# A change to a kernel

A Trainium2 kernel in raw Bass. Each change is traced through the code before it is run; then its result is given, and at the end why.

## The kernel

This version passes the check below.

~~~python
from contextlib import ExitStack
from itertools import product
import numpy as np
import concourse.bass as bass
from concourse import mybir
F32 = mybir.dt.float32
F32R = mybir.dt.float32r
I32 = mybir.dt.int32
ALU = mybir.AluOpType
ACT = mybir.ActivationFunctionType
P = 128
FIELDS = 26
VECS = FIELDS + 1
SLOT = 32
PER_MM = P // SLOT
QS = P // PER_MM
TILES_PER_CHUNK = 2
FGROUP = 4
LOOKED_UP = [2, 3, 7, 9, 10, 18]
GROUPS = [[0, 4, 8, 12], [1, 6, 11, 16], [5, 13, 21], [14, 20, 26], [15, 17, 19], [22, 23, 24, 25]]
GATHERED = [f for group in GROUPS for f in group if f < FIELDS]
assert sorted(GATHERED + LOOKED_UP) == list(range(FIELDS))
BANK = 512
PAIRS = FIELDS * VECS // 2
FIRST_PAIR = [f * (f - 1) // 2 for f in range(VECS)]
GRAM_M = P - SLOT + FIELDS
GRAM_Q = 8
def dlrm_tower(nc, x, ids, lookup_ids, tables, w1, b1, w2, b2, w3, y):
    B, D = x.shape
    T = B // P
    CHUNKS = T // TILES_PER_CHUNK
    H1, H2 = w1.shape[1], w2.shape[1]
    M1, M2 = H1 // P, H2 // P
    NCOL = TILES_PER_CHUNK * P
    SQ = TILES_PER_CHUNK * QS
    PAIR_CHUNKS = [(c, min(P, PAIRS - c)) for c in range(0, PAIRS, P)]
    K1 = len(PAIR_CHUNKS) + 1
    ROWS = tables[LOOKED_UP[0]].shape[0]
    KT = -(-ROWS // P)
    KP = ROWS // KT
    assert all(tables[f].shape[0] == ROWS == KT * KP for f in LOOKED_UP)
    NL = len(LOOKED_UP)
    ONEHOTS = NL // 2
    assert NL == 2 * ONEHOTS
    x_v = x.rearrange("(p t) d -> p t d", t=T)
    ids_v = ids.rearrange("(p t) f -> p t f", t=T)
    y_v = y.rearrange("(p t) o -> p (t o)", t=T)
    with ExitStack() as ctx:
        def sb(name, shape, dt=F32):
            return ctx.enter_context(nc.sbuf_tensor(name, shape, dt))
        def ps(name, shape):
            return ctx.enter_context(nc.psum_tensor(name, shape, F32))
        def sem(name):
            return ctx.enter_context(nc.semaphore(name))
        idx = [sb(f"idx{s}", [P, FIELDS], I32) for s in range(2)]
        rows = [sb(f"rows{s}", [P, len(GATHERED) + 1, D]) for s in range(2)]
        place = {f: n for n, f in enumerate(GATHERED + [FIELDS])}
        vecs = sb("vecs", [P, TILES_PER_CHUNK, QS, PER_MM, SLOT])
        staged = [sb(f"staged{b}", [P, KT * D]) for b in range(2)]
        table_hi = sb("table_hi", [KP, NL, KT, D], F32R)
        table_lo = sb("table_lo", [KP, NL, KT, D], F32R)
        row_no_i = sb("row_no_i", [KP, KT], I32)
        row_no = sb("row_no", [KP, KT])
        ids_bc = [sb(f"ids_bc{h}", [KP, ONEHOTS, NCOL], I32) for h in range(2)]
        onehot = sb("onehot", [KP, ONEHOTS, KT, NCOL], F32R)
        gram = sb("gram", [P, FIELDS, TILES_PER_CHUNK, QS])
        inter = sb("inter", [P, TILES_PER_CHUNK, FIRST_PAIR[-1] + SLOT])
        pairs_hi = sb("pairs_hi", [P, len(PAIR_CHUNKS), NCOL], F32R)
        pairs_lo = sb("pairs_lo", [P, len(PAIR_CHUNKS), NCOL], F32R)
        dense_next = sb("dense_next", [P, NCOL])
        dense_hi = sb("dense_hi", [P, NCOL], F32R)
        dense_lo = sb("dense_lo", [P, NCOL], F32R)
        hid1 = [sb(f"hid1_{b}", [P, NCOL]) for b in range(2)]
        hid1_hi = sb("hid1_hi", [P, M1, NCOL], F32R)
        hid1_lo = sb("hid1_lo", [P, M1, NCOL], F32R)
        hid2 = sb("hid2", [P, M2, NCOL])
        w1_hi = sb("w1_hi", [P, K1, H1], F32R)
        w1_lo = sb("w1_lo", [P, K1, H1], F32R)
        w2_hi = sb("w2_hi", [P, M1, H2], F32R)
        w2_lo = sb("w2_lo", [P, M1, H2], F32R)
        w3_sb = sb("w3_sb", [P, M2])
        b1_sb = sb("b1_sb", [P, M1])
        b2_sb = sb("b2_sb", [P, M2])
        y_sb = sb("y_sb", [P, T])
        ident = sb("ident", [P, P])
        tr_ps = [ps(f"tr_ps{b}", [P, FGROUP, P]) for b in range(2)]
        gram_ps = [ps(f"gram_ps{b}", [P, 2, BANK]) for b in range(2)]
        tower_ps = [ps(f"tower_ps{b}", [P, BANK]) for b in range(2)]
        weights_loaded = sem("weights_loaded")
        staged_loaded = [sem(f"staged_loaded{b}") for b in range(2)]
        staged_hi = sem("staged_hi")
        staged_split = sem("staged_split")
        hi_ready = sem("hi_ready")
        hid1_split = sem("hid1_split")
        row_no_done = sem("row_no_done")
        row_no_ready = sem("row_no_ready")
        ids_bc_loaded = [sem(f"ids_bc_loaded{h}") for h in range(2)]
        onehot_ready = [sem(f"onehot_ready{n}") for n in range(ONEHOTS)]
        idx_loaded = [sem(f"idx_loaded{s}") for s in range(2)]
        rows_loaded = [[sem(f"rows_loaded{s}_{g}") for g in range(len(GROUPS))] for s in range(2)]
        dense_loaded = [sem(f"dense_loaded{s}") for s in range(2)]
        ident_zeroed = sem("ident_zeroed")
        ident_ready = sem("ident_ready")
        pads_ready = sem("pads_ready")
        samples_up = [sem(f"samples_up{s}") for s in range(TILES_PER_CHUNK)]
        dense_ready = sem("dense_ready")
        tr_ready = sem("tr_ready")
        tr_evac = sem("tr_evac")
        gram_ready = sem("gram_ready")
        gram_evac = [sem(f"gram_evac{b}") for b in range(2)]
        tower_ready = sem("tower_ready")
        tower_evac = [sem(f"tower_evac{b}") for b in range(2)]
        y_stored = sem("y_stored")
        pool_gate = sem("pool_gate")
        pe_gate = sem("pe_gate")
        NG = len(GROUPS)
        TRS = NL + TILES_PER_CHUNK * NG
        GR = QS // GRAM_Q
        GRS = TILES_PER_CHUNK * GR
        SPLITS = 1 + len(PAIR_CHUNKS)
        def between(a, b):
            out, used = [], 0
            for n, step in enumerate(a):
                out.append(step)
                until = len(b) * (n + 1) // len(a)
                out += b[used:until]
                used = until
            return out + b[used:]
        N_P = len(PAIR_CHUNKS)
        S0, S1, S2, H0, H1 = 18, 4, 10, 20, 24
        def of(chunk, stage, *counts):
            return [(chunk, stage, *at) for at in product(*counts)]
        rows_of = lambda s: of(0, "rows", [s], range(NG))
        grams_of = lambda s: of(0, "gram", [s], range(GR))
        samples_of = lambda s: of(0, "samples", [s], range(1, VECS))
        onehots_of = lambda h: of(1, "onehots", [h], range(ONEHOTS), range(KT))
        before = lambda steps: [(chunk - 1, *step) for chunk, *step in steps]
        lookups = of(1, "lookup", range(NL))
        pairs, layer1s = of(-1, "pairs", range(N_P)), of(-1, "layer1", range(M1))
        layer2s, layer3s = of(-1, "layer2", range(M2)), of(-1, "layer3", range(TILES_PER_CHUNK))
        ROUND = (between(between(before(lookups[ONEHOTS:]), rows_of(0)[:3]) + between(rows_of(0)[3:], pairs[:2]),
                         between(before(onehots_of(1)[H1:]), before(samples_of(1)[S2:])))
                 + between(between(grams_of(0), pairs[2:] + layer1s[:3]), onehots_of(0)[:H0])
                 + between(layer1s[3:] + between(rows_of(1)[:-1], layer2s), onehots_of(0)[H0:] + samples_of(0)[:S0])
                 + rows_of(1)[-1:] + layer3s
                 + between(grams_of(1), samples_of(0)[S0:])
                 + of(0, "dense") + samples_of(1)[:S1]
                 + between(lookups[:ONEHOTS], between(onehots_of(1)[:H1], samples_of(1)[S1:S2])))
        FILL = []
        for n in range(ONEHOTS):
            FILL += of(1, "onehots", [0], [n], range(KT)) + of(1, "split", [n])
        for n in range(ONEHOTS):
            FILL += of(1, "lookup", [n]) + of(1, "onehots", [1], [n], range(KT)) + of(1, "split", [ONEHOTS + n])
        TR_USE = {tuple(at): n for n, at in enumerate(
            [at for ahead in (1, 0) for chunk, *at in ROUND if chunk == ahead and at[0] in ("lookup", "rows")])}
        assert len(TR_USE) == TRS and all(TR_USE["lookup", n] < TR_USE["rows", 0, NG - 1] for n in range(NL))
        AT_P = 0
        AT_1 = AT_P + N_P
        AT_2 = AT_1 + M1
        AT_3 = AT_2 + M2
        USES = AT_3 + 1
        assert USES % 2 == 0 and TRS % 2 == 0 and GRS % 2 == 0
        def chunks_of_w1(c, n):
            return [(w1_hi[0:n, c, :], w1_lo[0:n, c, :], w1[c * P:c * P + n, :])]
        pair_rows = [chunks_of_w1(c, size)[0] for c, (at, size) in enumerate(PAIR_CHUNKS)]
        dense_rows = (w1_hi[:, K1 - 1, :], w1_lo[:, K1 - 1, :], w1[PAIRS:PAIRS + D, :])
        LOADS = [[(table_hi[:, n].rearrange("p k d -> p (k d)"), table_lo[:, n].rearrange("p k d -> p (k d)"),
                   tables[f].rearrange("(p k) d -> p (k d)", k=KT))] for n, f in enumerate(LOOKED_UP)]
        w1_parts = pair_rows + [dense_rows]
        LOADS += [w1_parts[c:c + 2] for c in range(0, K1, 2)]
        LOADS += [[(w2_hi[:, c, :], w2_lo[:, c, :], w2[c * P:(c + 1) * P, :]) for c in range(M1)]]
        def staged_at(load):
            at = 0
            for hi, lo, src in LOADS[load]:
                rows_, cols = src.shape
                yield staged[load % 2][0:rows_, at:at + cols], hi, lo, src
                at += cols
        def staged_count(load):
            return 16 * sum(len(LOADS[n]) for n in range(load % 2, load + 1, 2))
        def gathered(g, chunks):
            return 16 * len([f for f in GROUPS[g] if f < FIELDS]) * chunks
        def transposed(s, chunks):
            return TRS * (chunks - 1) + TR_USE["rows", s, NG - 1] + 1
        def lookup_out(n):
            return tr_ps[TR_USE["lookup", n] % 2][:, 0:TILES_PER_CHUNK, :]
        block = ctx.enter_context(nc.Block())
        @block.sync
        def _(sp):
            def load_ids_bc(h, chunk):
                sp.dma_start(ids_bc[h][:], lookup_ids[h * ONEHOTS:(h + 1) * ONEHOTS, bass.ds(chunk * NCOL, NCOL)]
                             .unsqueeze(0).to_broadcast([KP, ONEHOTS, NCOL])).then_inc(ids_bc_loaded[h], 16)
            def load_next_ids_bc(h, chunk):
                sp.wait_ge(onehot_ready[ONEHOTS - 1], 2 * chunk - 1 + h)
                load_ids_bc(h, chunk)
            def load_idx(s, i):
                t = bass.ds(i * TILES_PER_CHUNK + s, 1)
                sp.dma_start(idx[s][:], ids_v[:, t, :].rearrange("p a f -> p (a f)")).then_inc(idx_loaded[s], 16)
            def load_dense(s, i):
                t = bass.ds(i * TILES_PER_CHUNK + s, 1)
                sp.dma_start(rows[s][:, place[FIELDS], :],
                             x_v[:, t, :].rearrange("p a d -> p (a d)")).then_inc(dense_loaded[s], 16)
            def load_tiles(i):
                for s in range(TILES_PER_CHUNK):
                    sp.wait_ge(tr_ready, transposed(s, i))
                    load_idx(s, i)
                    load_dense(s, i)
            load_idx(0, 0)
            load_ids_bc(0, 0)
            for n in range(len(LOADS)):
                if n >= 2:
                    sp.wait_ge(staged_split, n - 1)
                for dst, _, _, src in staged_at(n):
                    sp.dma_start(dst, src).then_inc(staged_loaded[n % 2], 16)
                if n == 1:
                    for s in range(TILES_PER_CHUNK):
                        if s > 0:
                            load_idx(s, 0)
                        load_dense(s, 0)
                    load_ids_bc(1, 0)
                if n == NL:
                    load_next_ids_bc(0, 1)
            with sp.Fori(1, CHUNKS - 1) as i:
                load_next_ids_bc(1, i)
                load_tiles(i)
                load_next_ids_bc(0, i + 1)
            load_next_ids_bc(1, CHUNKS - 1)
            load_tiles(CHUNKS - 1)
            for b in range(2):
                sp.wait_ge(tower_evac[b], CHUNKS * USES // 2 + 1)
            sp.dma_start(y_v, y_sb[:]).then_inc(y_stored, 16)
            sp.wait_ge(y_stored, 16)
        @block.gpsimd
        def _(pool):
            pool.memset(ident[:], 0.0).then_inc(ident_zeroed, 1)
            pool.wait_ge(ident_zeroed, 1)
            pool.affine_select(out=ident[:], in_=ident[:], compare_op=ALU.not_equal, fill=1.0, base=0,
                               pattern=[[-1, P]], channel_multiplier=1).then_inc(ident_ready, 1)
            pool.iota(row_no_i[:], pattern=[[1, KT]], base=0, channel_multiplier=KT).then_inc(row_no_done, 1)
            def gather_tile(i, s, first=False):
                if not first:
                    pool.wait_ge(tr_ready, transposed(s, i))
                pool.wait_ge(idx_loaded[s], 16 * i + 16)
                pool.sem_inc(pool_gate)
                for g, group in enumerate(GROUPS):
                    for f in group:
                        if f < FIELDS:
                            pool.indirect_dma_start(
                                out=rows[s][:, place[f], :], out_offset=None, in_=tables[f][:, :],
                                in_offset=bass.IndirectOffsetOnAxis(ap=idx[s][:, f:f + 1], axis=0),
                            ).then_inc(rows_loaded[s][g], 16)
            for s in range(TILES_PER_CHUNK):
                gather_tile(0, s, first=True)
            with pool.Fori(1, CHUNKS) as i:
                for s in range(TILES_PER_CHUNK):
                    gather_tile(i, s)
        @block.tensor
        def _(pe):
            pe.wait_ge(ident_ready, 1)
            def look_up(i, n, first=False):
                pe.wait_ge(tr_evac, TRS * i + TR_USE["lookup", n] + 1)
                pe.wait_ge(onehot_ready[n % ONEHOTS], 2 * i + n // ONEHOTS + 1)
                if first:
                    pe.wait_ge(staged_split, n + 1)
                products = [(part, k) for part in (table_hi, table_lo) for k in range(KT)]
                for part, k in products:
                    last = nc.tensor.matmul(lookup_out(n), part[:, n, k, :], onehot[:, n % ONEHOTS, k, :],
                                            start=(part, k) == products[0], stop=(part, k) == products[-1])
                last.then_inc(tr_ready, 1)
            def transpose_rows(i, s, g):
                group = GROUPS[g]
                n = TR_USE["rows", s, g]
                pe.wait_ge(rows_loaded[s][g], gathered(g, i + 1))
                if FIELDS in group:
                    pe.wait_ge(dense_loaded[s], 16 * (i + 1))
                pe.wait_ge(tr_evac, TRS * i + n + 1)
                for k, f in enumerate(group):
                    last = nc.tensor.transpose(tr_ps[n % 2][:, k, :], rows[s][:, place[f], :], ident[:])
                last.then_inc(tr_ready, 1)
            def gram_products(i, s, r):
                if r == 0:
                    pe.wait_ge(tr_evac, transposed(s, i + 1) + 2)
                n = s * GR + r
                pe.wait_ge(gram_evac[n % 2], 2 * (GRS // 2 * i + n // 2 + 1))
                for k in range(GRAM_Q):
                    q = r * GRAM_Q + k
                    o = gram_ps[n % 2][0:GRAM_M, k // 4, (k % 4) * PER_MM * FIELDS:(k % 4 + 1) * PER_MM * FIELDS]
                    last = nc.tensor.matmul(o, vecs[:, s, q, :, :].rearrange("p j f -> p (j f)")[:, 0:GRAM_M],
                                            vecs[:, s, q, :, 1:VECS], start=True, stop=True)
                last.then_inc(gram_ready, 1)
            def tower_bank(i, n):
                pe.wait_ge(tower_evac[n % 2], USES // 2 * i + n // 2 + 1)
                return tower_ps[n % 2]
            def tower_evacuated(i, n):
                for b in range(2):
                    pe.wait_ge(tower_evac[b], USES // 2 * i + (n + 1 - b) // 2 + 1)
            def pairs_up(i, c):
                at, size = PAIR_CHUNKS[c]
                done = next((f - 1 for f in range(1, VECS) if FIRST_PAIR[f] >= at + size), FIELDS)
                for up in samples_up:
                    pe.wait_ge(up, FIELDS * i + done + 1)
                o = tower_bank(i, AT_P + c)
                for s in range(TILES_PER_CHUNK):
                    last = nc.tensor.transpose(o[0:size, s * P:(s + 1) * P], inter[:, s, at:at + size], ident[:])
                last.then_inc(tower_ready, 1)
            def products(out, terms):
                for n, (w, x) in enumerate(terms):
                    last = nc.tensor.matmul(out, w, x, start=n == 0, stop=n == len(terms) - 1)
                last.then_inc(tower_ready, 1)
            def layer1(i, m):
                if m == 0:
                    pe.wait_ge(dense_ready, i + 1)
                    tower_evacuated(i, AT_1)
                o = tower_bank(i, AT_1 + m)
                terms = []
                for c, (at, size) in enumerate(PAIR_CHUNKS + [(PAIRS, D)]):
                    w_hi, w_lo = (w[0:size, c, m * P:(m + 1) * P] for w in (w1_hi, w1_lo))
                    x_hi, x_lo = ((pairs_hi[0:size, c, :], pairs_lo[0:size, c, :]) if at < PAIRS
                                  else (dense_hi[:], dense_lo[:]))
                    terms += [(w_hi, x_hi), (w_hi, x_lo), (w_lo, x_hi)]
                products(o[:, 0:NCOL], terms)
            def layer2(i, m):
                if m == 0:
                    pe.wait_ge(hid1_split, M1 * (i + 1) + 2)
                o = tower_bank(i, AT_2 + m)
                terms = []
                for c in range(M1):
                    w_hi, w_lo = (w[:, c, m * P:(m + 1) * P] for w in (w2_hi, w2_lo))
                    terms += [(w_hi, hid1_hi[:, c, :]), (w_hi, hid1_lo[:, c, :]), (w_lo, hid1_hi[:, c, :])]
                products(o[:, 0:NCOL], terms)
            def layer3(i, s):
                if s == 0:
                    tower_evacuated(i, AT_3)
                o = tower_bank(i, AT_3)
                for c in range(M2):
                    last = nc.tensor.matmul(o[:, s:s + 1], hid2[:, c, s * P:(s + 1) * P], w3_sb[:, c:c + 1],
                                            start=c == 0, stop=c == M2 - 1)
                if s == TILES_PER_CHUNK - 1:
                    last.then_inc(tower_ready, 1)
            stages = {"rows": transpose_rows, "gram": gram_products, "pairs": pairs_up,
                      "layer1": layer1, "layer2": layer2, "layer3": layer3}
            def take_round(i, chunks, first=False, steps=ROUND):
                for chunk, stage, *at in steps:
                    if chunk in chunks:
                        if stage == "lookup":
                            look_up(i + chunk, *at, first)
                        elif stage in stages:
                            stages[stage](i + chunk, *at)
            take_round(-1, [1], first=True, steps=FILL)
            take_round(0, [0, 1], first=True)
            pe.wait_ge(staged_split, len(LOADS))
            pe.wait_ge(weights_loaded, 16 * 3)
            with pe.Fori(1, CHUNKS - 1) as i:
                take_round(i, [-1, 0, 1])
            take_round(CHUNKS - 1, [-1, 0])
            take_round(CHUNKS, [-1])
        def evacuate(eng, copy, quads, relu=None, make_onehots=None, subtract=None):
            act_too = subtract is None
            def split_load(load):
                parts = list(staged_at(load))
                if act_too:
                    eng.wait_ge(staged_loaded[load % 2], staged_count(load))
                    for whole, hi, lo, _ in parts:
                        last = copy(hi, whole)
                    last.then_inc(staged_hi, 1)
                else:
                    eng.wait_ge(staged_hi, load + 1)
                    for whole, hi, lo, _ in parts:
                        last = subtract(lo, whole, hi)
                    last.then_inc(staged_split, 1)
            def evac_lookup(i, n):
                if act_too:
                    eng.wait_ge(tr_ready, TRS * i + TR_USE["lookup", n] + 1)
                    out = vecs[:, :, :, :, LOOKED_UP[n]].rearrange("p s q j -> p s j q")
                    src = lookup_out(n).rearrange("p s (j q) -> p s j q", j=PER_MM)
                    copy(out, src).then_inc(tr_evac, 1)
            def evac_rows(i, s, g):
                if not act_too:
                    return
                group = GROUPS[g]
                n = TR_USE["rows", s, g]
                step = group[1] - group[0]
                eng.wait_ge(tr_ready, TRS * i + n + 1)
                out = vecs[:, s, :, :, group[0]:group[-1] + 1:step].rearrange("p q j f -> p f j q")
                src = tr_ps[n % 2][:, 0:len(group), :].rearrange("p f (j q) -> p f j q", j=PER_MM)
                if group[-1] == FIELDS:
                    copy(dense_next[:, s * P:(s + 1) * P], tr_ps[n % 2][:, len(group) - 1, :])
                copy(out, src).then_inc(tr_evac, 1)
            def evac_gram(i, s, r, first):
                n = s * GR + r
                eng.wait_ge(gram_ready, GRS * i + n + 1)
                if r == 0 and not first:
                    eng.wait_ge(samples_up[s], FIELDS * i + 1)
                for j in quads:
                    quad = slice(j * SLOT, min((j + 1) * SLOT, GRAM_M))
                    src = gram_ps[n % 2][quad, :, 0:4 * PER_MM * FIELDS].rearrange(
                        "p b (k j f) -> p b k j f", k=4, j=PER_MM)[:, :, :, j, :]
                    out = gram[quad, :, s, r * GRAM_Q:(r + 1) * GRAM_Q].rearrange(
                        "p f (b k) -> p b k f", b=2)
                    last = copy(out, src)
                last.then_inc(gram_evac[n % 2], 1)
            def samples(i, s, f):
                if f == 1:
                    for b in range(2):
                        eng.wait_ge(gram_evac[b], 2 * (GRS // 2 * i + (s + 1) * GR // 2 + 1))
                eng.wait_ge(samples_up[s], FIELDS * i + f)
                nc.vector.transpose(inter[:, s, FIRST_PAIR[f]:FIRST_PAIR[f] + SLOT],
                                    gram[:, f - 1, s, :]).then_inc(samples_up[s], 1)
            def keep_dense(i):
                if act_too:
                    eng.wait_ge(tr_evac, TRS * (i + 1) + 2)
                    copy(dense_hi[:], dense_next[:]).then_inc(hi_ready, 1)
                else:
                    eng.wait_ge(hi_ready, SPLITS * i + 1)
                    subtract(dense_lo[:], dense_next[:], dense_hi[:]).then_inc(dense_ready, 1)
            def evac_tower(i, stage, at):
                n = {"pairs": AT_P, "layer1": AT_1, "layer2": AT_2, "layer3": AT_3}[stage] + at
                o = tower_ps[n % 2]
                if stage == "pairs":
                    size = PAIR_CHUNKS[at][1]
                    src = o[0:size, 0:NCOL]
                    hi, lo = (part[0:size, at, :] for part in (pairs_hi, pairs_lo))
                    if act_too:
                        eng.wait_ge(tower_ready, USES * i + n + 1)
                        copy(hi, src).then_inc(hi_ready, 1)
                    else:
                        eng.wait_ge(hi_ready, SPLITS * i + at + 2)
                        subtract(lo, src, hi).then_inc(tower_evac[n % 2], 1)
                    return
                if stage == "layer1":
                    bias = b1_sb[:, at:at + 1]
                    if act_too:
                        eng.wait_ge(tower_ready, USES * i + n + 1)
                        relu(hid1_hi[:, at, :], o[:, 0:NCOL], bias)
                        eng.wait_ge(hid1_split, M1 * i + at + 1)
                        relu(hid1[at % 2][:], o[:, 0:NCOL], bias).then_inc(tower_evac[n % 2], 1)
                    else:
                        eng.wait_ge(tower_evac[n % 2], USES // 2 * i + n // 2 + 2)
                        subtract(hid1_lo[:, at, :], hid1[at % 2][:], hid1_hi[:, at, :]).then_inc(hid1_split, 1)
                    return
                if not act_too:
                    return
                if stage == "layer2":
                    eng.wait_ge(tower_ready, USES * i + n + 1)
                    relu(hid2[:, at, :], o[:, 0:NCOL], b2_sb[:, at:at + 1]).then_inc(tower_evac[n % 2], 1)
                elif at == TILES_PER_CHUNK - 1:
                    eng.wait_ge(tower_ready, USES * i + AT_3 + 1)
                    copy(y_sb[:, bass.ds(i * TILES_PER_CHUNK, TILES_PER_CHUNK)],
                         tower_ps[AT_3 % 2][:, 0:TILES_PER_CHUNK]).then_inc(tower_evac[AT_3 % 2], 1)
            def take_round(i, chunks, first=False, steps=ROUND):
                weights = iter(range(NL, len(LOADS)) if first else [])
                for chunk, stage, *at in steps:
                    if chunk not in chunks:
                        continue
                    if stage == "rows":
                        evac_rows(i, *at)
                    elif stage == "gram":
                        evac_gram(i, *at, first)
                        if (load := next(weights, None)) is not None:
                            split_load(load)
                    elif stage == "split":
                        split_load(*at)
                    elif stage == "dense":
                        keep_dense(i)
                    elif stage == "lookup":
                        evac_lookup(i + chunk, *at)
                    elif stage not in ("samples", "onehots"):
                        evac_tower(i + chunk, stage, *at)
                    elif not act_too:
                        {"samples": samples, "onehots": make_onehots}[stage](i + chunk, *at)
            if act_too:
                for _ in range(2):
                    eng.sem_inc(tr_evac)
                for b in range(2):
                    eng.sem_inc(tower_evac[b])
            else:
                for s in range(TILES_PER_CHUNK):
                    eng.sem_inc(samples_up[s])
                eng.sem_inc(hid1_split)
                eng.sem_inc(hid1_split)
            for b in range(2):
                eng.sem_inc(gram_evac[b])
            take_round(-1, [1], steps=FILL)
            eng.wait_ge(pads_ready, 3)
            eng.wait_ge(weights_loaded, 16 * 3)
            take_round(0, [0, 1], first=True)
            with eng.Fori(1, CHUNKS - 1) as i:
                take_round(i, [-1, 0, 1])
            take_round(CHUNKS - 1, [-1, 0])
            take_round(CHUNKS, [-1])
        @block.vector
        def _(dve):
            def copy(o, a):
                return nc.vector.tensor_copy(o, a)
            for s in range(TILES_PER_CHUNK):
                nc.vector.memset(vecs[:, s, :, :, VECS:SLOT], 0.0).then_inc(pads_ready, 1)
            dve.wait_ge(pads_ready, TILES_PER_CHUNK)
            nc.vector.memset(gram[P - SLOT:P, :, :, :], 0.0).then_inc(pads_ready, 1)
            dve.wait_ge(row_no_done, 1)
            nc.vector.tensor_copy(row_no[:], row_no_i[:]).then_inc(row_no_ready, 1)
            dve.wait_ge(row_no_ready, 1)
            def make_onehots(i, h, o, k):
                if h == 1 and k == 0:
                    dve.wait_ge(tr_ready, TRS * i + TR_USE["lookup", o] + 1)
                if o == 0 and k == 0:
                    dve.wait_ge(ids_bc_loaded[h], 16 * (i + 1))
                made = nc.vector.tensor_scalar(onehot[:, o, k, :], ids_bc[h][:, o, :], row_no[:, k:k + 1], None,
                                               ALU.is_equal)
                if k == KT - 1:
                    made.then_inc(onehot_ready[o], 1)
            def subtract(o, a, b):
                return nc.vector.tensor_tensor(o, a, b.bitcast(F32), ALU.subtract)
            evacuate(dve, copy, [0], make_onehots=make_onehots, subtract=subtract)
        @block.scalar
        def _(act):
            with nc.allow_non_contiguous_dma(reason="biases and W_top3 one value per partition"):
                act.dma_start(w3_sb[:], w3.rearrange("(c p) o -> p (c o)", p=P)).then_inc(weights_loaded, 16)
                act.dma_start(b1_sb[:], b1.rearrange("(c p) -> p c", p=P)).then_inc(weights_loaded, 16)
                act.dma_start(b2_sb[:], b2.rearrange("(c p) -> p c", p=P)).then_inc(weights_loaded, 16)
            def copy(o, a):
                return nc.scalar.activation(o, a, ACT.Copy)
            def relu(o, a, bias):
                return nc.scalar.activation(o, a, ACT.Relu, bias=bias)
            evacuate(act, copy, [1, 2, 3], relu=relu)
def kernel(**inputs):
    import numpy as _np
    import concourse.bacc as _bacc
    from concourse import mybir as _mybir
    from concourse.bass_utils import run_bass_kernel_spmd as _run
    nc = _bacc.Bacc("TRN2", target_bir_lowering=False, num_devices=1)
    arrays, aps = {}, {}
    for name, a in inputs.items():
        a = _np.ascontiguousarray(a)
        arrays[f"in_{name}"] = a
        aps[name] = nc.dram_tensor(f"in_{name}", a.shape, _mybir.dt.from_np(a.dtype), kind="ExternalInput").ap()
    order = _np.ascontiguousarray(inputs["ids"]).reshape(P, -1, FIELDS)[:, :, LOOKED_UP].transpose(2, 1, 0)
    arrays["in_lookup_ids"] = _np.ascontiguousarray(order).reshape(len(LOOKED_UP), -1)
    lookup_ids = nc.dram_tensor("in_lookup_ids", arrays["in_lookup_ids"].shape, _mybir.dt.int32, kind="ExternalInput").ap()
    first_row = [a * FIELDS - a * (a - 1) // 2 for a in range(VECS)]
    rows = [first_row[a] + f - a - 1 for f in range(VECS) for a in range(f)]
    rows += range(PAIRS, PAIRS + P)
    arrays["in_W_top1"] = _np.ascontiguousarray(inputs["W_top1"])[rows]
    y = nc.dram_tensor("out_y", (inputs["ids"].shape[0], 1), _mybir.dt.float32, kind="ExternalOutput").ap()
    dlrm_tower(nc, aps["r_dense_x"], aps["ids"], lookup_ids, [aps[f"tbl_{f}"] for f in range(FIELDS)],
               aps["W_top1"], aps["b_top1"], aps["W_top2"], aps["b_top2"], aps["W_top3"], y)
    return _run(nc, [arrays], core_ids=[0]).results[0]["out_y"]
~~~

## The check

Each version is built for the chip and then run in the instruction-level simulator with its race detector on. The run must end, and the outputs must be finite and agree with the reference within bounds. A version can fail by a data race, a semaphore race, a deadlock, NaN or inf, wrong values, a read of memory that it has not written, or a refusal by the build. The simulator fills memory that was never written with NaN and refuses most reads of bytes that still belong to an earlier tile.

## Change 1, to the kernel above

~~~diff
--- before.py
+++ after.py
@@ -127,7 +127,7 @@
                 used = until
             return out + b[used:]
         N_P = len(PAIR_CHUNKS)
-        S0, S1, S2, H0, H1 = 18, 4, 10, 20, 24
+        S0, S1, S2, S3, H0, H1 = 18, 6, 12, 22, 20, 24
         def of(chunk, stage, *counts):
             return [(chunk, stage, *at) for at in product(*counts)]
         rows_of = lambda s: of(0, "rows", [s], range(NG))
@@ -142,10 +142,14 @@
                          between(before(onehots_of(1)[H1:]), before(samples_of(1)[S2:])))
                  + between(between(grams_of(0), pairs[2:] + layer1s[:3]), onehots_of(0)[:H0])
                  + between(layer1s[3:] + between(rows_of(1)[:-1], layer2s), onehots_of(0)[H0:] + samples_of(0)[:S0])
-                 + rows_of(1)[-1:] + layer3s
+                 + rows_of(1)[-1:] + layer3s + of(0, "dense")
                  + between(grams_of(1), samples_of(0)[S0:])
-                 + of(0, "dense") + samples_of(1)[:S1]
+                 + samples_of(1)[:S1]
                  + between(lookups[:ONEHOTS], between(onehots_of(1)[:H1], samples_of(1)[S1:S2])))
+        DRAIN = (before(samples_of(1)[S2:S3]) + of(-1, "layer1 step", [N_P], range(M1))
+                 + pairs[:1] + before(samples_of(1)[S3:]) + pairs[1:2] + of(-1, "layer1 step", [0], range(M1)) + pairs[2:]
+                 + of(-1, "layer1 step", range(1, N_P), range(M1)) + of(-1, "layer1 sum", range(M1))
+                 + of(-1, "layer2 step", range(M1), range(M2)) + of(-1, "layer2 sum", range(M2)) + layer3s)
         FILL = []
         for n in range(ONEHOTS):
             FILL += of(1, "onehots", [0], [n], range(KT)) + of(1, "split", [n])
@@ -181,6 +185,8 @@
             return 16 * len([f for f in GROUPS[g] if f < FIELDS]) * chunks
         def transposed(s, chunks):
             return TRS * (chunks - 1) + TR_USE["rows", s, NG - 1] + 1
+        def drain_bank(m):
+            return gram_ps[m // 2][:, m % 2]
         def lookup_out(n):
             return tr_ps[TR_USE["lookup", n] % 2][:, 0:TILES_PER_CHUNK, :]
         block = ctx.enter_context(nc.Block())
@@ -302,31 +308,51 @@
                 for s in range(TILES_PER_CHUNK):
                     last = nc.tensor.transpose(o[0:size, s * P:(s + 1) * P], inter[:, s, at:at + size], ident[:])
                 last.then_inc(tower_ready, 1)
-            def products(out, terms):
-                for n, (w, x) in enumerate(terms):
-                    last = nc.tensor.matmul(out, w, x, start=n == 0, stop=n == len(terms) - 1)
-                last.then_inc(tower_ready, 1)
+            def products(out, w_hi, w_lo, x_hi, x_lo, first, last):
+                nc.tensor.matmul(out, w_hi, x_hi, start=first, stop=False)
+                nc.tensor.matmul(out, w_hi, x_lo, start=False, stop=False)
+                return nc.tensor.matmul(out, w_lo, x_hi, start=False, stop=last)
+            def layer1_step(out, c, m):
+                size = PAIR_CHUNKS[c][1] if c < N_P else D
+                w_hi, w_lo = (w[0:size, c, m * P:(m + 1) * P] for w in (w1_hi, w1_lo))
+                x_hi, x_lo = ((pairs_hi[0:size, c, :], pairs_lo[0:size, c, :]) if c < N_P
+                              else (dense_hi[:], dense_lo[:]))
+                return products(out, w_hi, w_lo, x_hi, x_lo, c == N_P, c == N_P - 1)
             def layer1(i, m):
                 if m == 0:
                     pe.wait_ge(dense_ready, i + 1)
                     tower_evacuated(i, AT_1)
-                o = tower_bank(i, AT_1 + m)
-                terms = []
-                for c, (at, size) in enumerate(PAIR_CHUNKS + [(PAIRS, D)]):
-                    w_hi, w_lo = (w[0:size, c, m * P:(m + 1) * P] for w in (w1_hi, w1_lo))
-                    x_hi, x_lo = ((pairs_hi[0:size, c, :], pairs_lo[0:size, c, :]) if at < PAIRS
-                                  else (dense_hi[:], dense_lo[:]))
-                    terms += [(w_hi, x_hi), (w_hi, x_lo), (w_lo, x_hi)]
-                products(o[:, 0:NCOL], terms)
+                o = tower_bank(i, AT_1 + m)[:, 0:NCOL]
+                for c in [N_P] + list(range(N_P)):
+                    last = layer1_step(o, c, m)
+                last.then_inc(tower_ready, 1)
+            def layer2_step(out, c, m):
+                w_hi, w_lo = (w[:, c, m * P:(m + 1) * P] for w in (w2_hi, w2_lo))
+                return products(out, w_hi, w_lo, hid1_hi[:, c, :], hid1_lo[:, c, :], c == 0, c == M1 - 1)
             def layer2(i, m):
                 if m == 0:
                     pe.wait_ge(hid1_split, M1 * (i + 1) + 2)
-                o = tower_bank(i, AT_2 + m)
-                terms = []
+                o = tower_bank(i, AT_2 + m)[:, 0:NCOL]
                 for c in range(M1):
-                    w_hi, w_lo = (w[:, c, m * P:(m + 1) * P] for w in (w2_hi, w2_lo))
-                    terms += [(w_hi, hid1_hi[:, c, :]), (w_hi, hid1_lo[:, c, :]), (w_lo, hid1_hi[:, c, :])]
-                products(o[:, 0:NCOL], terms)
+                    last = layer2_step(o, c, m)
+                last.then_inc(tower_ready, 1)
+            def drain_layer1(i, c, m):
+                if m == 0 and c == N_P:
+                    pe.wait_ge(dense_ready, i + 1)
+                    for b in range(2):
+                        pe.wait_ge(gram_evac[b], 2 * (GRS // 2 * (i + 1) + 1))
+                elif m == 0:
+                    n = AT_P + c
+                    pe.wait_ge(tower_evac[n % 2], USES // 2 * i + n // 2 + 2)
+                last = layer1_step(drain_bank(m)[:, 0:NCOL], c, m)
+                if c == N_P - 1:
+                    last.then_inc(tower_ready, 1)
+            def drain_layer2(i, c, m):
+                if m == 0:
+                    pe.wait_ge(hid1_split, M1 * i + c + 3)
+                last = layer2_step(tower_ps[(AT_2 + m) % 2][:, 0:NCOL], c, m)
+                if c == M1 - 1:
+                    last.then_inc(tower_ready, 1)
             def layer3(i, s):
                 if s == 0:
                     tower_evacuated(i, AT_3)
@@ -337,7 +363,8 @@
                 if s == TILES_PER_CHUNK - 1:
                     last.then_inc(tower_ready, 1)
             stages = {"rows": transpose_rows, "gram": gram_products, "pairs": pairs_up,
-                      "layer1": layer1, "layer2": layer2, "layer3": layer3}
+                      "layer1": layer1, "layer2": layer2, "layer3": layer3,
+                      "layer1 step": drain_layer1, "layer2 step": drain_layer2}
             def take_round(i, chunks, first=False, steps=ROUND):
                 for chunk, stage, *at in steps:
                     if chunk in chunks:
@@ -352,7 +379,7 @@
             with pe.Fori(1, CHUNKS - 1) as i:
                 take_round(i, [-1, 0, 1])
             take_round(CHUNKS - 1, [-1, 0])
-            take_round(CHUNKS, [-1])
+            take_round(CHUNKS, [-1], steps=DRAIN)
         def evacuate(eng, copy, quads, relu=None, make_onehots=None, subtract=None):
             act_too = subtract is None
             def split_load(load):
@@ -413,8 +440,11 @@
                     eng.wait_ge(hi_ready, SPLITS * i + 1)
                     subtract(dense_lo[:], dense_next[:], dense_hi[:]).then_inc(dense_ready, 1)
             def evac_tower(i, stage, at):
+                stage, *draining = stage.split()
+                if "step" in draining:
+                    return
                 n = {"pairs": AT_P, "layer1": AT_1, "layer2": AT_2, "layer3": AT_3}[stage] + at
-                o = tower_ps[n % 2]
+                o = drain_bank(at) if stage == "layer1" and draining else tower_ps[n % 2]
                 if stage == "pairs":
                     size = PAIR_CHUNKS[at][1]
                     src = o[0:size, 0:NCOL]
@@ -464,7 +494,7 @@
                     elif stage == "lookup":
                         evac_lookup(i + chunk, *at)
                     elif stage not in ("samples", "onehots"):
-                        evac_tower(i + chunk, stage, *at)
+                        evac_tower(i + chunk, stage, at[0])
                     elif not act_too:
                         {"samples": samples, "onehots": make_onehots}[stage](i + chunk, *at)
             if act_too:
@@ -486,7 +516,7 @@
             with eng.Fori(1, CHUNKS - 1) as i:
                 take_round(i, [-1, 0, 1])
             take_round(CHUNKS - 1, [-1, 0])
-            take_round(CHUNKS, [-1])
+            take_round(CHUNKS, [-1], steps=DRAIN)
         @block.vector
         def _(dve):
             def copy(o, a):
~~~

### Trace

1. Hunks, in order.
 - Constants: S1 goes 4→6, S2 goes 10→12, and S3=22 is new. This moves where sample steps fall.
 - ROUND: "dense" moves from after `grams_of(1)` to after `layer3s`. This touches dense_hi, dense_lo, hi_ready and dense_ready.
 - DRAIN: a new step list for the last round.
 - `drain_bank(m)`: `gram_ps[m // 2][:, m % 2]`, the four gram banks.
 - PE: products, layer1 and layer2 are rebuilt from steps, with the dense rows summed first. `drain_layer1` and `drain_layer2` are new, with waits on gram_evac, tower_evac and hid1_split.
 - PE, ACT and DVE run DRAIN in round CHUNKS. `evac_tower` parses "layer1 sum", "layer2 sum" and "step", and its call passes `at[0]`.

2. Numbers. PAIRS=351, so the chunks are 128, 128, 95 and N_P=3. `layer1s[3:]` and four banks suggest M1=4. The shape of w2 is not printed. USES=3+M1+M2+1 must be even, so M2 is even. A staged buffer holds KT·128 columns and must take 2·H1 of w1 and M1·H2 of w2. H1=512, H2=256 and KT=8 (1024 columns) fit everything, and KT=8 agrees with 24=3·KT. Then USES=10, AT_1=3, AT_2=7, AT_3=9, SPLITS=4, TRS=18, GRS=8.

3. Does the earlier dense overwrite dense_hi while PE still reads it? In round i, layer1(i-1) is the reader. ACT's order is now layer3 of chunk i-1, which waits `tower_ready` ≥ 10(i-1)+10, then `copy(dense_hi[:], dense_next[:])`. The Trainium skill's TensorE page states that matmuls start and complete in program order, so layer3's increment covers layer1's reads. DVE writes dense_lo only after hi_ready ≥ 4i+1, which follows that copy. Round 0 has no earlier reader.

4. Is dense_next complete by then? ACT waits tr_evac ≥ 18(i+1)+2. The two initial increments plus 18 uses end with `rows_of(1)[-1:]`, which stands before dense. No lookup of the next chunk has counted yet. The value is exact, and ACT has already issued all of it.

5. When is dense_next next written? At rows (0, 3) of round i+1. ACT has by then evacuated lookups 3 to 5 of that chunk. Those need onehot_ready from `onehots_of(1)`, which DVE issues after its dense subtract, so the write follows the read.

6. Can the move deadlock? DVE at dense waits for ACT, and ACT waits for PE's layer3. PE needs layer2's evacuation and hid1_split, and both lie earlier in the DVE and ACT lists. PE's layer3 needs no gram of tile 1. hi_ready keeps its numbering: pairs of i-1 end at 4i, and dense i gives 4i+1.

7. Sample split in ROUND. 14 samples (f=13..26) now spread over the 11 steps of the first section. Pair 0 is item 8, after 14·8//11=10 samples (through f=22). Its requirement is f=16, since FIRST_PAIR[17]=136≥128. Pair 1 is item 10, after 14·10//11=12 samples (through f=24), and it needs 23. Pair 2 comes after all of them. DVE therefore never waits on a pair whose samples it has yet to issue.

8. Do the early samples f=1..12 of tile 1 overwrite inter while PE reads the previous chunk? They write columns up to 66+32=98, inside pair chunk 0. DVE has already subtracted pair 0 in that round, behind hi_ready, which followed tower_ready. Closed.

9. Main-loop layer1 runs c=3,0,1,2. `first` is c==3 and `last` is c==2, so start falls on the first matmul and stop on the twelfth. There is one tower_ready per m. layer2 keeps its order and its wait of M1·(i+1)+2.

10. DRAIN, gram banks, with i=CHUNKS-1. The dense step at m=0 waits gram_evac[b] ≥ 8(i+1)+2. Each b starts at 2 (one from ACT, one from DVE) and gains 4 grams × 2 engines per chunk, so the total is exactly 8(i+1)+2. Every read of the four banks has finished. Each m has its own bank, so four open sums do not clear one another. Output is 256 fp32 columns, inside one 2 KiB bank.

11. DRAIN, pairs. DVE issues f=13..22, then pair 0 (needs 16), then f=23..26, then pair 1 (needs 23). Sample 17 writes from column 136 and sample 24 from 276, clear of the ranges being transposed. Step c at m=0 waits tower_evac: c=0 wants [0]≥5i+2, c=1 wants [1]≥5i+2, c=2 wants [0]≥5i+3. With the initial 1, those are the values after each pair's subtract. `pairs_up` for pair 2 wants [0]≥5i+2, so pair 0 has left the bank.

12. DRAIN, tower_ready. Pairs bring it to 10i+3, the c=2 steps to +4..+7, the layer2 steps at c=3 to +8 and +9, layer3 to +10. `evac_tower` for "layer1 sum" waits 10i+n+1 with n=3..6, which agrees, and reads `drain_bank(at)`, the bank PE wrote. PE's "sum" names are absent from `stages`, and "step" returns early on ACT and DVE.

13. tower_evac now also counts sums that sit in gram banks. Could DVE's pair 2 increment and ACT's n=4 increment on [0] swap? PE's first c=2 step waits for pair 2, and ACT's sum waits for PE, so no. DVE's subtract waits [1]≥5i+3 at n=3 and [0]≥5i+4 at n=4, which match.

14. `drain_layer2` waits hid1_split ≥ 4i+c+3: the initial 2 plus 4i plus c+1 subtracts. Hid1_hi[c] precedes that subtract through tower_evac. Its outputs are tower_ps[1] (m=0) and tower_ps[0] (m=1), last read by pairs 1 and 2, which PE already waited for. With M2=2 the two interleaved sums lie in different banks; M2=4 would not, but 4·512 columns would not fit 1024 staged columns. "layer2 sum" reads tower_ps[n%2], n=7 and 8, the same banks.

15. layer3 waits [0]≥5i+6 and [1]≥5i+5, which count uses 0,2,4,6,8 and 1,3,5,7. Its own increment gives [1]=5i+6. SP's final wait, CHUNKS·5+1, is met on both.

16. ACT in DRAIN: the sum at=2 waits hid1_split ≥ 4i+3, given by DVE's first subtract, which needs only sum 0. No cycle.

17. Weighing. No fault was found. The riskiest new access is the layer1 sum in the gram banks, closed by the `gram_evac` wait at 8(i+1)+2. The remaining doubt is the unprinted M1, M2 and KT. The forecast is a pass.

Verdict before the run: it passes the check (chance of passing: 92 in 100).

### Result

The version passed the check.

## Why change 1 passed

A near version deadlocked:

~~~text
DeadlockException: Deadlock detected!
simulate(): machine quiescent with 27 timeline(s) still parked — deadlock:
  core 0 I-151: parked on SemWait { wait: SyncWait { sync_type: semaphore, id: 142, ant_name: Some("tower_evac0"), wait_mode: sem_ge_imm, wait_value: Some(41), wait_reg: None }, receive_overhead_ns: 0 }
  core 0 I-1536: parked on SemWait { wait: SyncWait { sync_type: semaphore, id: 134, ant_name: Some("samples_up1"), wait_mode: sem_ge_imm, wait_value: Some(206), wait_reg: None }, receive_overhead_ns: 12 }
[cut]
~~~

From that version to this one:

~~~diff
--- before.py
+++ after.py
@@ -148,5 +148,5 @@
                  + between(lookups[:ONEHOTS], between(onehots_of(1)[:H1], samples_of(1)[S1:S2])))
         DRAIN = (before(samples_of(1)[S2:S3]) + of(-1, "layer1 step", [N_P], range(M1))
-                 + pairs[:2] + before(samples_of(1)[S3:]) + of(-1, "layer1 step", [0], range(M1)) + pairs[2:]
+                 + pairs[:1] + before(samples_of(1)[S3:]) + pairs[1:2] + of(-1, "layer1 step", [0], range(M1)) + pairs[2:]
                  + of(-1, "layer1 step", range(1, N_P), range(M1)) + of(-1, "layer1 sum", range(M1))
                  + of(-1, "layer2 step", range(M1), range(M2)) + of(-1, "layer2 sum", range(M2)) + layer3s)
~~~

The easiest place to break was the DVE order in DRAIN. DVE, in one queue, makes the samples that PE's `pairs_up` transposes and then subtracts each transposed chunk.

Pair chunk 1 ends at column 256. `FIRST_PAIR[23]` is 253 and `FIRST_PAIR[24]` is 276, so `done` is 23 and PE waits for `samples_up` at 26i+24. `before(samples_of(1)[S2:S3])` with S3=22 issues only f=13..22. `pairs[:1] + before(samples_of(1)[S3:]) + pairs[1:2]` puts f=23..26 before DVE's pair 1 step.

The near version had `pairs[:2]` first. DVE stopped at pair 1 on `hi_ready`, which needs ACT's copy, then PE's transpose, then sample 23, still behind it in the DVE list. The message shows `samples_up1` parked at 206 = 26·7+24, so i=7, the last of 8 chunks. That is likely PE's wait in `pairs_up`; the message names no engine. `tower_evac0` at 41 = 8·10/2+1 is SP's final wait, a consequence.

The deciding rule is from the code: a queue must not wait on a result that needs a later instruction of the same queue. The message agrees.

On a chip. No chip run of this version is shown, and a pass in the simulator leaves that open.

The trace in hindsight. The forecast was right. Step 11 decided it: samples 13 to 22, then pair 0, then 23 to 26, with pair 1 needing sample 23. That is the order the near version broke. The doubt in steps 2 and 17 over unprinted shapes narrows: 41 and 206 fit USES=10, hence M1+M2=6, and 8 chunks. The split into M1=4 and M2=2, and KT=8, rested on inference from the printed constants, and no message prints them.

To carry over. When a drain order is rewritten for several engines that share one step list, compute the last sample each transposed chunk needs and check that the producing queue issues it before its own wait on that chunk.
